# A change to a kernel

A Trainium2 kernel in raw Bass. Each change is traced through the code before it is run; then its result is given, and at the end why.

## The inputs

From the reference program:

~~~python
kernel_name = 'mk_flamingo_gated_d2_seqx_r8_64de3c'
~~~

The reference program's inputs, by name, type and shape:

~~~text
x: float32 [2, 256, 128]
ctx_1024: float32 [2, 512, 128]
g_xattn: float32 [2]
g_ffn: float32 [2]
L0_xattn_Wq: float32 [128, 128]
L0_xattn_bq: float32 [128]
L0_xattn_Wk: float32 [128, 128]
L0_xattn_bk: float32 [128]
L0_xattn_Wv: float32 [128, 128]
L0_xattn_bv: float32 [128]
L0_xattn_Wo: float32 [128, 128]
L0_xattn_bo: float32 [128]
L0_ffn_gate_w: float32 [8, 128]
L0_ffn_ln_w: float32 [128]
L0_ffn_ln_b: float32 [128]
L0_ffn_fc1s: float32 [8, 512, 128]
L0_ffn_b1s: float32 [8, 512]
L0_ffn_fc2s: float32 [8, 128, 512]
L0_ffn_b2s: float32 [8, 128]
L1_xattn_W_Q: float32 [128, 128]
L1_xattn_b_Q: float32 [128]
L1_xattn_W_K: float32 [128, 128]
L1_xattn_b_K: float32 [128]
L1_xattn_W_V: float32 [128, 128]
L1_xattn_b_V: float32 [128]
L1_xattn_W_O: float32 [128, 128]
L1_xattn_b_O: float32 [128]
L1_ffn_router_w: float32 [16, 128]
L1_ffn_gate_up_proj: float32 [16, 128, 256]
L1_ffn_down_proj: float32 [16, 128, 128]
L1_ffn_shared_gate_w: float32 [512, 128]
L1_ffn_shared_up_w: float32 [512, 128]
L1_ffn_shared_down_w: float32 [128, 512]
~~~

## The kernel

This version passes the check below. Parts that the changes do not touch are left out, as marked.

~~~python
from contextlib import ExitStack
import concourse.bass as bass
from concourse import mybir
P = 128
D = 128
NB = 2
SQ = 256
SK = 512
T = NB * SQ
NT = T // P
KC = SK // P
H = 16
DH = D // H
EPS = 1e-5
SCALE = DH ** -0.5
E0 = 8
CAP0 = T // E0
FF0 = 512
FC0 = FF0 // P
PR0 = E0 * CAP0 // P
HE = 2 * E0
HT = T // 2
MEMBER = 256
E1 = 16
F1 = 128
WIN = 128
LAST = T - WIN
PLACES = T + WIN
WIDE = PLACES + WIN
PC1 = PLACES // P
MORE = T // WIN
SF = 512
SFC = SF // P
TERMS = [(i, j) for i in range(3) for j in range(3)]
NROW = len(TERMS) * DH
GH = 4
ZROW = 64
MROW = 96
KROWS = MROW + 2 * GH
HPE = 8
NG = H // GH
UNITS = NB * NG
C_VEC = 0
V_BQ, V_BK, V_BV, V_LNW, V_LNB, V_BQ1, V_BK1, V_BV1 = range(8)
C_B1 = 8
C_GATE = C_B1 + E0 * FC0
C_ROUT = C_GATE + E0
C_END = C_ROUT + E1
K_ID = 0
K_HE = K_ID + P
K_HS = K_HE + H
K_RANK = K_HS + H
K_WSEL = K_RANK + E1
K_TRI = K_WSEL + PR0 * 3 * E0
K_IOTA = K_TRI + P
K_ONE = K_IOTA + CAP0
K_END = K_ONE + P
LN_ORDER = [0, 1, 4, 2, 3]
def ln_done(k, i):
    return LN_ORDER.index(k) * NT + i + 1
ALU = mybir.AluOpType
ACT = mybir.ActivationFunctionType
AX_X = mybir.AxisListType.X
# ... lines 64 to 67 left out
def build(nc, x, small, consts, selq, onerows, gates, rows, ctxT, w0, w1, fc1T, fc2, b2, shGU, shD, gateup, down, kscr, qscr, out):
    with ExitStack() as ctx:
        def sb(name, shape, dt=F32):
            return ctx.enter_context(nc.sbuf_tensor(name, shape, dt))
        def sem(name):
            return ctx.enter_context(nc.semaphore(name))
        bank = ctx.enter_context(nc.psum_tensor("bank", [P, 8, 512], F32))
        krows = kscr.rearrange("p k s -> (p k) s").rearrange("(j d h) s -> j d h s", j=3, d=DH)
        qrows = nc.dram_tensor("q_rows", (3, DH, H, SQ), BF16).ap()
        x_sb = sb("x_sb", [P, NT, D])
        small_sb = sb("small_sb", [P, C_END])
        const_sb = sb("const_sb", [P, K_END])
        gates_sb = sb("gates_sb", [P, 4])
        rows_sb = sb("rows_sb", [1, 2, D])
        ctxT_sb = sb("ctxT_sb", [D, NB * SK])
        w0_sb = sb("w0_sb", [P, 4, D])
# ... lines 84 to 91 left out
        def vec(n):
            return small_sb[:, C_VEC + n:C_VEC + n + 1]
        arena = sb("arena", [P, 6 * NT * SK])
        def at(pos, n, pattern, dt=F32, **k):
            v = arena[:, pos:pos + n]
            return (v.bitcast(dt) if dt is not F32 else v).rearrange(pattern, **k)
        def view(n, pattern, **k):
            return at(n * NT * SK, NT * SK, pattern, **k)
# ... lines 100 to 115 left out
        selq_bf = sb("selq_bf", [P, 3, HPE, NROW], BF16)
# ... lines 117 to 119 left out
        zeros_bf = quiet[:, 0:P]
        bvcol = sb("bvcol", [P, 2, P])
        bias = sb("bias", [P, 2, D])
# ... lines 123 to 128 left out
        def late_view(at, n, pattern, dt=F32, **k):
            v = late[:, at:at + n]
            return (v.bitcast(dt) if dt is not F32 else v).rearrange(pattern, **k)
# ... lines 132 to 181 left out
        probs1 = arena[:, 0:2 * GH * KC * SQ].rearrange("p (n c q) -> p n c q", n=2 * GH, c=KC)
# ... lines 183 to 188 left out
        oh = sb("oh", [P, NT, E1], BF16)
        count = sb("count", [P, E1])
# ... lines 191 to 195 left out
        placed = sb("placed", [P, NT, E1])
        place = sb("place", [P, NT])
        starts_int = sb("starts_int", [1, 1 + E1], I32)
        general_int = sb("general_int", [1, E1 * MORE], I32)
        most = sb("most", [1, 1])
# ... lines 201 to 214 left out
        L = {n: sem("load_" + n) for n in ("x", "small", "const", "const_b", "gates", "rows", "ctx", "selq", "selq_up", "w0", "w0_b", "ctx_b", "w1", "fc1", "fc2",
                                           "b2", "sh", "gu", "down")}
        S = {n: sem(n) for n in (
# ... lines 218 to 231 left out
        LN_MV = sem("ln_meanvar")
        LN_RS = sem("ln_rstd")
        RES = sem("residual")
        LN_N = sem("ln_normed")
        FIRSTB = [6, 2, 3, 4]
        PACKB = [None, None, 2, 3, 4, 5, 2, 3]
        TAILT, TAILO = 7, (6, 7)
        SHB = [2, 4, 0, 6]
        SELB = [2, 2, 3, 3, 4]
        SUMB = 5
        FINB = [2, 3, 6, 7]
        SCB = [6, 7, 0, 1]
        SUMB1 = [6] * (UNITS - 1) + [2]
        ROWB = [6, 7, 4, 5]
        HIDB = [0, 1, 6, 7]
# ... lines 247 to 294 left out
        def _(pool):
# ... lines 296 to 300 left out
            def link(ins):
                gc[0] += 1
                ins.then_inc(S["gchain"], 1)
                pool.wait_ge(S["gchain"], gc[0])
            link(pool.memset(minus_half[:], -0.5))
            def ln_rstd(k, i):
                pool.wait_ge(LN_MV, ln_done(k, i + 1))
                pool.tensor_scalar(rstd[:, k, i:i + 2].unsqueeze(2), meanvar[:, k, i:i + 2, 1:2], EPS, None, ALU.add)\
                    .then_inc(S["gchain"], 1)
                gc[0] += 1
                pool.wait_ge(S["gchain"], gc[0])
                pool.tensor_tensor(rstd[:, k, i:i + 2], rstd[:, k, i:i + 2], minus_half[:, i:i + 2], ALU.pow)\
                    .then_inc(LN_RS, 2)
            def residual_bias(l, src):
                pool.wait_ge(S["tanh_done"], 1)
                pool.wait_ge(S["bias_sb"], l + 1)
                link(pool.tensor_scalar(gbias[:, l, :], bias[:, l, :], tanhg[:, l:l + 1], None, ALU.mult))
                if l:
                    pool.wait_ge(RES, (1 + 1) * NT)
                for i in range(NT):
                    pool.tensor_tensor(xb_sb[:, i, :], src[:, i, :], gbias[:, l, :], ALU.add).then_inc(S["xb"], 1)
# ... lines 322 to 327 left out
            link(pool.tensor_scalar(member[:], ident, float(-MEMBER), None, ALU.mult))
            pool.tensor_tensor(tri_member[:], member[:], const_sb[:, K_TRI:K_TRI + P], ALU.add).then_inc(S["consts_bf"], 1)
            pool.tensor_scalar(iota_bf[:], const_sb[:, K_IOTA:K_IOTA + CAP0], float(-MEMBER - 1), None, ALU.add)\
                .then_inc(S["consts_bf"], 1)
            hs = const_sb[:, K_HS:K_HS + H]
            pool.tensor_copy(va0[:, :, :, DH:DH + 1], hs.unsqueeze(1).unsqueeze(3).to_broadcast([P, NB * KC, H, 1]))
            for b in range(NB):
                pool.wait_ge(S["v0_sb"], b + 1)
                pool.tensor_tensor(va0[:, b * KC:(b + 1) * KC, :, 0:DH],
                                   v0[:, b, :].rearrange("p (c h d) -> p c h d", c=KC, h=H),
                                   hs.unsqueeze(1).unsqueeze(3).to_broadcast([P, KC, H, DH]), ALU.mult)\
                    .then_inc(S["va0_sb"], KC)
            residual_bias(0, x_sb)
            for i in (0, 2):
# ... lines 342 to 345 left out
            link(pool.tensor_scalar(minus_mean[:].unsqueeze(2), meanvar[:, 4, :, 0:1], -1.0, None, ALU.mult))
            pool.tensor_tensor(minus_mean[:], minus_mean[:], rstd[:, 4, :], ALU.mult).then_inc(S["yn_shift"], 1)
            pool.wait_ge(S["score_sb"], 1)
            pool.wait_ge(S["k1_hi"], NB)
# ... lines 350 to 365 left out
            for i in range(NT):
                if i == 0:
                    link(pool.tensor_scalar(xg[:], normed[1][:], tanhg[:, 2:3], None, ALU.mult))
                pool.tensor_tensor(xg[:, i, :], xg[:, i, :], res[0][:, i, :], ALU.add).then_inc(S["xg_sb"], 1)
            pool.wait_ge(S["kept_sb"], 1)
            pool.wait_ge(L["b2"], 16)
# ... lines 372 to 386 left out
            for i in (0, 2):
                ln_rstd(3, i)
            pool.wait_ge(S["s1_ps"], UNITS * GH)
            pool.iota(iota_places, [[1, PLACES]], base=0, channel_multiplier=0,
                      allow_small_or_imprecise_dtypes=True).then_inc(S["iota_places_set"], 1)
            pool.memset(zT[:, PLACES:WIDE], 0.0).then_inc(S["iota_places_set"], 1)
            pool.wait_ge(S["sigma_sb"], 1)
            for i in range(NT):
# ... lines 395 to 401 left out
        def _(pe):
            def mm(o, lhsT, rhs, start=True, stop=True, **k):
                return pe.matmul(o, lhsT, rhs, start=start, stop=stop, **k)
            def transpose(o, src, n=P):
                return pe.transpose(o, src, ident[0:n, 0:n])
            def keep_running(n, at_bank, at=0):
                for _ in range(n):
                    mm(bank[:, at_bank, at:T], zeros_bf, selq_bf[:].rearrange("p k h r -> p (k h r)")[:, at:T])
            def normed0_turned(i):
                pe.wait_ge(LN_N, 0 * NT + i + 1)
                transpose(bank[:, 4 + i // 2 * 2, i % 2 * P:(i % 2 + 1) * P], normed[0][:, i, :]).then_inc(S["nT0_ps"], 1)
            def keys0(b):
                mm(bank[:, b, :], w0_sb[:, 1, :], ctxT_sb[:, b * SK:(b + 1) * SK]).then_inc(S["k0_ps"], 1)
            def queries0(half):
                pe.wait_ge(S["nT0_sb"], 2 * half + 2)
                mm(bank[:, 2 + half, 0:SQ], w0_sb[:, 0, :], normedT[0][:, 2 * half:2 * half + 2, :].rearrange("p i t -> p (i t)"))\
                    .then_inc(S["q0_ps"], 2)
            def scores0(i):
                pe.wait_ge(S["k0_sb"], i // 2 + 1)
                pe.wait_ge(S["q0_sb"], i + 1)
                mm(bank[:, 4 + i, :], q0T[:, i, :], k0[:, i // 2, :]).then_inc(S["sc0_ps"], 1)
            def values0(b):
                for c in range(b * KC, (b + 1) * KC):
                    mm(bank[:, 2 + b, (c % KC) * P:(c % KC + 1) * P], ctxT_sb[:, c * P:(c + 1) * P],
                       w0_sb[:, 2, :]).then_inc(S["v0_ps"], 1)
            def probs0_turned(i):
                pe.wait_ge(S["probs0_sb"], i + 1)
                if i == 0:
                    pe.wait_ge(S["bias_sb"], 1)
                if i >= 2:
                    pe.wait_ge(S["v0_sb"], i - 1)
                for c in range(KC):
                    ins = transpose(bank[:, i, c * P:(c + 1) * P], probs0[:, i, c * P:(c + 1) * P])
                ins.then_inc(S["p0T_ps"], 1)
            def weighted0(i):
                pe.wait_ge(S["p0T_sb"], i + 1)
                pe.wait_ge(S["va0_sb"], KC * (i // 2 + 1))
                for c in range(KC):
                    ins = mm(bank[:, 4 + i, 0:H * (DH + 1)], probs0T[:, i, c * P:(c + 1) * P],
                             va0[:, (i // 2) * KC + c, :, :], start=c == 0, stop=c == KC - 1)
                ins.then_inc(S["pv0_ps"], 1)
            def attention0_turned(i):
                pe.wait_ge(S["att0"], i + 1)
                transpose(bank[:, i, 0:P], att[0][:, i, :, :]).then_inc(S["attT0_ps"], 1)
            def project0(i):
                pe.wait_ge(S["attT0_sb"], i + 1)
                mm(bank[:, 4 + i, 0:D], attT[0][:, i, :], w0_sb[:, 3, :]).then_inc(S["o0_ps"], 1)
            pe.wait_ge(S["quiet_set"], 1)
            for _ in range(11):
# ... lines 451 to 466 left out
            pe.wait_ge(L["w0_b"], 16)
            values0(0)
            scores0(3)
            pe.wait_ge(S["bvcol_set"], 2)
            pe.wait_ge(L["rows"], 16)
            pe.wait_ge(L["const_b"], 16)
            mm(bank[:, 0, 0:D], bvcol[:, 0, :], w0_sb[:, 3, :], stop=False)
            mm(bank[:, 0, 0:D], const_sb[0:1, K_ONE:K_ONE + P], rows_sb[0:1, 0, :], start=False).then_inc(S["bias_ps"], 1)
            probs0_turned(0)
            values0(1)
            probs0_turned(1)
            weighted0(0)
            probs0_turned(2)
            weighted0(1)
# ... lines 481 to 510 left out
            mm(bank[:, 6, 0:D], bvcol[:, 1, :], w1_sb[:, 3, :], stop=False)
            mm(bank[:, 6, 0:D], const_sb[0:1, K_ONE:K_ONE + P], rows_sb[0:1, 1, :], start=False).then_inc(S["bias_ps"], 1)
            pe.wait_ge(L["selq"], 16)
            keep_running(16, 7)
            pe.wait_ge(S["bias_sb"], 2)
            pe.wait_ge(S["edge_sb"], 1)
            transpose(bank[:, 6, 0:HE], edge[:].to_broadcast([HE, P]), HE).then_inc(S["edge_ps"], 1)
            keep_running(1, 7)
            mm(bank[:, 7, 0:T], zeros_bf, selq_bf[:].rearrange("p k h r -> p (k h r)")[:, 0:T], stop=False)
            def all_before(o, mask, k, n):
                mm(o.rearrange("p (i e) -> p i e", e=E0), ones_bf[:], mask[:, k, :].unsqueeze(1).to_broadcast([P, n, E0]),
                   start=False, stop=False)
# ... lines 523 to 533 left out
            def count_before(pb, mask, n):
                for i in range(NT):
                    o = bank[:, pb, i * n:(i + 1) * n]
                    for k in range(i):
                        mm(o, ones_bf[:], mask[:, k, :], start=k == 0, stop=False)
                    ins = mm(o, tri_bf[:], mask[:, i, :], start=i == 0)
                return ins
# ... lines 541 to 555 left out
            pe.wait_ge(S["k1_sb"], NB)
            pe.wait_ge(S["va1_sb"], NB * KC)
            for i in range(NT):
                for c in range(PR0):
# ... lines 560 to 564 left out
            def hidden_rows(c):
                if c == 3:
                    pe.wait_ge(S["kept_sb"], 1)
                for u in range(2):
                    e = 2 * c + u
                    ins = mm(bank[u * CAP0:(u + 1) * CAP0, ROWB[c], :], yT[:, e * CAP0:(e + 1) * CAP0], fc1T_sb[:, e, :])
                ins.then_inc(S["fc1_ps"], 1)
            def hidden_turned(c):
                pe.wait_ge(S["fc1_sb"], c + 1)
                if c < 2:
                    pe.wait_ge(S["sel0T_sb"], c + 1)
                for f in range(FC0):
                    ins = transpose(bank[:, HIDB[c], f * P:(f + 1) * P], hid_rows[:, c, f * P:(f + 1) * P])
                ins.then_inc(S["hid_ps"], 1)
            def expert_out(c):
                pe.wait_ge(S["hidg_sb"], c + 1)
                if c < 2:
                    pe.wait_ge(S["sel0T_sb"], c + 3)
                for f in range(FC0):
                    for u in range(2):
                        ins = mm(bank[u * CAP0:(u + 1) * CAP0, 2 + c, 0:D], hidg[:, c, u, f, :],
                                 fc2_sb[:, 2 * c + u, f, :], start=f == 0, stop=f == FC0 - 1)
                ins.then_inc(S["fc2_ps"], 1)
# ... lines 588 to 601 left out
            for i in range(NT):
# ... lines 603 to 605 left out
                ins.then_inc(S["sc_ps"], 1)
            def normed2_turned(i, at_bank, col):
                pe.wait_ge(LN_N, 2 * NT + i + 1)
                return transpose(bank[:, at_bank, col:col + P], normed[2][:, i, :])
# ... lines 610 to 620 left out
            def next_ring():
                n = ring[0]
                ring[0] += 1
                before = [k for k in range(n) if RING_BANK[k] == RING_BANK[n]]
                if not before:
                    pass
                elif RING[before[-1]][0] == "max":
                    pe.wait_ge(S["mrow_sb"], RING[before[-1]][1] + 1)
                else:
                    pe.wait_ge(S["ring_free"], READ[before[-1]])
                return RING_BANK[n]
            def pack_part(h, part, at_bank, col):
                pick = selq_bf if h < HPE else selq_up
                return mm(bank[0:NROW, at_bank, col:col + SQ], pick[:, part, h % HPE, :], q3[:, part, 0:SQ],
                          start=part == 0, stop=part == 2)
            def pack_q(pair):
                if PACKB[pair] == 5:
                    pe.wait_ge(S["q1_sb"], NT)
                elif pair - 4 >= 2:
                    pe.wait_ge(S["qpack_sb"], 2 * (pair - 4) + 2)
                else:
                    pe.wait_ge(S["qpack_sb"], FIRSTB.index(PACKB[pair]) + 1)
                for h in (2 * pair, 2 * pair + 1):
                    for part in range(3):
                        ins = pack_part(h, part, PACKB[pair], (h % 2) * SQ)
                ins.then_inc(S["qp_ps"], 2)
            def raw_scores(u, j, qt):
                b, g = divmod(u, NG)
                h = g * GH + j
                r = next_ring()
                mm(bank[:, r, :], qpack[0:NROW, b, h, qt * P:(qt + 1) * P], kpack[0:NROW, h, b * SK:(b + 1) * SK])\
                    .then_inc(S["ring_full"], 1)
            def max_rows(u):
                r = next_ring()
                pe.wait_ge(S["minus_max_set"], u + 1)
                for qt in range(2):
                    ins = mm(bank[MROW:KROWS, r, qt * P:(qt + 1) * P],
                             minus_max[:, u % 2, qt, :, :].rearrange("p k j -> p (k j)"), ident_bf[:])
                ins.then_inc(S["mrow_ps"], 1)
            def scores(u, j):
# ... lines 661 to 663 left out
                if n >= 2:
                    pe.wait_ge(S["probs1_sb"], n - 1)
                else:
                    pe.wait_ge(S["qpack_sb"], H)
# ... lines 668 to 672 left out
                    s0 = b * SK + kc * P
                    ins = mm(bank[:, 2 + 2 * (n % 2) + kc // 2, (kc % 2) * SQ:(kc % 2 + 1) * SQ],
                             kpack[0:KROWS, h, s0:s0 + P], qpack[0:KROWS, b, h, :])
                ins.then_inc(S["s1_ps"], 1)
            def weighted(u, kc):
                b, g = divmod(u, NG)
                if kc == 0:
                    pe.wait_ge(S["probs1_sb"], (u + 1) * GH)
                    if u == 0:
                        pe.wait_ge(S["qpack_sb"], 1)
                    elif SUMB1[u] == SUMB1[u - 1]:
                        pe.wait_ge(S["outT1_sb"], u)
                for j in range(GH):
                    ins = mm(bank[32 * j:32 * j + DH + 1, SUMB1[u], 0:SQ], va1[:, b * KC + kc, g * GH + j, :],
                             probs1[:, (u % 2) * GH + j, kc, :], start=kc == 0, stop=kc == KC - 1)
                if kc == KC - 1:
                    ins.then_inc(S["pv1_ps"], 1)
            def out_rows(u):
                pe.wait_ge(S["outT1_sb"], u + 1)
                r = next_ring()
                for qt in range(2):
                    ins = transpose(bank[:, r, qt * P:(qt + 1) * P], outT1[:, u % 2, qt * P:(qt + 1) * P])
                ins.then_inc(S["ring_full"], 1)
# ... lines 696 to 751 left out
            for i in (2, 3):
                mm(bank[:, TAILO[i - 2], 0:D], attT[1][:, i, :], w1_sb[:, 3, :]).then_inc(S["o1_ps"], 1)
            def shared_gate_up(f, k, tokens):
                return mm(bank[:, SHB[f] + k, tokens], shGU_sb[:, k, f * P:(f + 1) * P],
                          normedT[3][:].rearrange("p i t -> p (i t)")[:, tokens])
            pe.wait_ge(L["sh"], 32)
            pe.wait_ge(S["probs1_sb"], UNITS * GH)
            for f in range(3):
                for k in range(2):
                    shared_gate_up(f, k, slice(0, SQ))
            keep_running(6, 1, SQ)
            for i in (2, 3):
                pe.wait_ge(LN_N, 3 * NT + i + 1)
# ... lines 765 to 769 left out
            pe.wait_ge(L["sh"], 32)
            def shared_in(f):
                for k in range(2):
                    ins = shared_gate_up(f, k, slice(SQ if f < 3 else 0, T))
                ins.then_inc(S["shg_ps"], 1)
            gate_ps, up_ps, down_ps = (bank[:, b:b + 2, :].rearrange("p b n -> p (b n)") for b in (0, 6, 2))
            def no_window(at_bank):
                for w, n in ((0, T), (1, WIDE - T)):
                    mm(bank[:, at_bank + w, 0:n], zeros_bf, selq_bf[:].rearrange("p k h r -> p (k h r)")[:, 0:n])
            def gate_up(e, at):
                for k, o in ((0, gate_ps), (1, up_ps)):
                    ins = mm(o[:, bass.ds(at, WIN)], gateup_sb[:, e, k * F1:(k + 1) * F1], zT[:, bass.ds(at, WIN)])
                return ins
            def project(e, at):
                return mm(down_ps[:, bass.ds(at, WIN)], down_sb[:, e, :], hid1[:, bass.ds(at, WIN)])
            def shared_down(i):
                for f in range(SFC):
                    ins = mm(bank[:, SUMB, i * P:(i + 1) * P], shh[:, f, i * P:(i + 1) * P], shD_sb[:, f, :],
                             start=f == 0, stop=f == SFC - 1)
                return ins
            def routed(over):
                def general(one):
                    for e in range(E1):
                        for k in range(MORE):
                            n = e * MORE + k
                            one(e, pe.value_load(general_int[0:1, n:n + 1], min_val=0, max_val=PLACES))
                def sel1_turned(i, chunks):
                    for c in chunks:
                        ins = pe.transpose(bank[:, SELB[c], :].bitcast(BF16)[:, (c % 2) * T + i * P:(c % 2) * T + (i + 1) * P],
                                           sel1[:, i, c * P:(c + 1) * P], ident_bf[:])
                    return ins
                def gathered(at_bank, col, tokens, part):
                    for i in range(NT):
                        ins = mm(bank[:, at_bank, col:col + tokens.stop - tokens.start], zn3[:, part, i, :], sel1[:, i, tokens],
                                 start=i == 0 and part == 0, stop=i == NT - 1 and part == 2)
                    return ins
                pe.wait_ge(S["shh_sb"], 1)
                for i in range(NT):
                    pe.wait_ge(S["sel1_sb"], i + 1)
                    ins = sel1_turned(i, range(PC1 - 1))
                ins.then_inc(S["sel1T_ps"], 1)
                pe.wait_ge(S["shh_sb"], 2)
                pe.wait_ge(S["zn_p"], 1)
                gathered(5, 0, slice(0, T), 0)
                for i in range(NT):
                    ins = sel1_turned(i, (PC1 - 1,))
                ins.then_inc(S["sel1T_ps"], 1)
                pe.wait_ge(S["zn_p"], 2)
                gathered(5, 0, slice(0, T), 1)
                pe.wait_ge(S["zn_p3"], 1)
                gathered(5, 0, slice(0, T), 2).then_inc(S["zT_ps"], 1)
                pe.wait_ge(S["shh_sb"], 3)
                no_window(0)
                pe.wait_ge(S["sel1T_sb"], PC1)
                for part in range(3):
                    ins = gathered(4, T // 2, slice(T, PLACES), part)
                ins.then_inc(S["zT_ps"], 1)
                pe.wait_ge(S["shh_sb"], SFC)
                no_window(6)
                pe.wait_ge(L["gu"], 32)
                pe.wait_ge(S["zT_sb"], 2)
                pe.wait_ge(S["iota_places_set"], 2)
                for e in range(E1 - 1):
                    gate_up(e, first[e])
                if over:
                    pe.wait_ge(S["general_set"], 1)
                    general(gate_up)
                gate_up(E1 - 1, first[E1 - 1]).then_inc(S["gu_ps"], 1)
                no_window(2)
                shared_down(0)
                shared_down(1)
                pe.wait_ge(L["down"], 16)
                pe.wait_ge(S["hid1_sb"], 1)
                for e in range(E1 - 1):
                    project(e, first[e])
                if over:
                    general(project)
                project(E1 - 1, first[E1 - 1]).then_inc(S["down_ps"], 1)
# ... lines 848 to 881 left out
        def _(act):
            act.dma_start(const_sb[:, 0:K_RANK], consts[:, 0:K_RANK]).then_inc(L["const"], 16)
            act.dma_start(w0_sb[:, 0:2, :], w0[:, 0:2, :]).then_inc(L["w0"], 16)
            act.dma_start(w0_sb[:, 2:4, :], w0[:, 2:4, :]).then_inc(L["w0_b"], 16)
            act.wait_ge(S["quiet_set"], 1)
            act.activation(tanhg[:, 0:1], quiet[:, 0:1], ACT.Tanh)
            def copies(ps, sbs, dst, src):
                for i in range(NT):
                    act.wait_ge(S[ps], i + 1)
                    act.copy(dst(i), src(i)).then_inc(S[sbs], 1)
            act.wait_ge(L["small"], 16)
            for half in range(2):
# ... lines 894 to 897 left out
                act.activation(q0T[:, 2 * half:2 * half + 2, :].rearrange("p i t -> p (i t)"), bank[:, 2 + half, 0:SQ],
                               ACT.Identity, bias=vec(V_BQ)).then_inc(S["q0_sb"], 2)
            act.wait_ge(L["gates"], 16)
            act.activation(tanhg[:], gates_sb[:], ACT.Tanh).then_inc(S["tanh_done"], 1)
            def probabilities(i):
                act.wait_ge(S["shift0"], i + 1)
                act.activation(probs0[:, i, :], shifted[:, i, :], ACT.Exp, scale=SCALE).then_inc(S["probs0_sb"], 1)
            def probs0_copied(i):
                act.wait_ge(S["p0T_ps"], i + 1)
                act.copy(probs0T[:, i, :], bank[:, i, :]).then_inc(S["p0T_sb"], 1)
            def attention0_copied(i):
                act.wait_ge(S["attT0_ps"], i + 1)
                act.copy(attT[0][:, i, :], bank[:, i, 0:P]).then_inc(S["attT0_sb"], 1)
            def values0_copied(b):
                act.wait_ge(S["v0_ps"], (b + 1) * KC)
                act.copy(v0[:, b, :], bank[:, 2 + b, :]).then_inc(S["v0_sb"], 1)
            probabilities(0)
            probabilities(1)
            values0_copied(0)
            act.wait_ge(S["bias_ps"], 1)
            act.copy(bias[:, 0, :], bank[:, 0, 0:D]).then_inc(S["bias_sb"], 1)
            probabilities(2)
            probs0_copied(0)
            values0_copied(1)
            probabilities(3)
            probs0_copied(1)
            probs0_copied(2)
# ... lines 925 to 936 left out
            act.wait_ge(S["sh0"], 1)
            act.activation(ex[:], ex[:], ACT.Exp).then_inc(S["ex0"], 1)
            act.wait_ge(L["const"], 16)
            act.wait_ge(L["const_b"], 16)
            act.copy(tri_bf[:], const_sb[:, K_TRI:K_TRI + P]).then_inc(S["consts_bf"], 1)
            act.copy(ones_bf[:], const_sb[:, K_ONE:K_ONE + P]).then_inc(S["consts_bf"], 1)
            act.copy(ident_bf[:], ident).then_inc(S["consts_bf"], 1)
            act.wait_ge(S["yn_shift"], 1)
            for i in range(NT):
                act.wait_ge(LN_N, 1 * NT + i + 1)
                act.activation(yn[:, i, :], normed[1][:, i, :], ACT.Identity, bias=minus_mean[:, i:i + 1],
                               scale=rstd[:, 4, i:i + 1]).then_inc(S["yn_sb"], 1)
            act.wait_ge(S["yn_sb"], NT)
            act.copy(yn3[:, 0, :, :], yn[:]).then_inc(S["yn_p"], 1)
# ... lines 951 to 956 left out
            for c in range(NB * KC):
                act.wait_ge(S["v1_ps"], KC * (c // KC + 1))
                act.copy(va1[:, c, :, 0:DH], bank[:, 2 + c // KC, (c % KC) * P:(c % KC + 1) * P]
                         .rearrange("p (h d) -> p h d", d=DH)).then_inc(S["va1_sb"], 1)
            act.wait_ge(S["bias_ps"], 2)
            act.copy(bias[:, 1, :], bank[:, 6, 0:D]).then_inc(S["bias_sb"], 1)
            act.wait_ge(S["sel0T_ps"], NT)
            for c in range(PR0):
# ... lines 965 to 976 left out
            def pack_head(h):
                act.wait_ge(S["qp_ps"], h + 1)
                act.copy(qpack[0:NROW, 0, h, :], bank[0:NROW, FIRSTB[h], 0:SQ]).then_inc(S["qpack_sb"], 1)
            def pack(pair):
                act.wait_ge(S["qp_ps"], 2 * pair + 2)
                act.copy(qpack[0:NROW, 0, 2 * pair:2 * pair + 2, :],
                         bank[0:NROW, PACKB[pair], :].rearrange("p (h t) -> p h t", h=2)).then_inc(S["qpack_sb"], 2)
            act.activation(sig[:, 0, :], gates_sb[:], ACT.Exp)
            for h in range(GH):
                pack_head(h)
            act.wait_ge(S["nT2_ps"], NT)
            act.copy(normedT[2][:, 2:4, :].rearrange("p i t -> p (i t)"), bank[:, 5, 0:SQ]).then_inc(S["nT2_sb"], 2)
            for s in range(UNITS + 5):
                for j in range(GH):
# ... lines 991 to 996 left out
                        act.copy(outT1[:, u % 2, :], bank[:, SUMB1[u], 0:SQ]).then_inc(S["outT1_sb"], 1)
                    n = s * GH + j - SCORE_LAG
                    if 0 <= n < UNITS * GH:
                        act.wait_ge(S["s1_ps"], n + 1)
                        if n // GH >= 2:
                            act.wait_ge(S["pv1_ps"], n // GH - 1)
                        act.activation(probs1[:, n % (2 * GH), :, :],
                                       bank[:, 2 + 2 * (n % 2):4 + 2 * (n % 2), :], ACT.Exp, scale=SCALE)\
                            .then_inc(S["probs1_sb"], 1)
                    if j == max_slot(s) and 0 <= s - 1 < UNITS:
                        u = s - 1
                        act.wait_ge(S["mrow_ps"], u + 1)
                        b, g = divmod(u, NG)
                        r = RING_BANK[RING.index(("max", u))]
                        act.copy(qpack[MROW:KROWS, b, g * GH:(g + 1) * GH, :],
                                 bank[MROW:KROWS, r, 0:SQ].unsqueeze(1).to_broadcast([2 * GH, GH, SQ]))\
                            .then_inc(S["mrow_sb"], 1)
                    if (s, j) == (0, 1):
                        act.wait_ge(S["q1_ps"], NT)
                        act.activation(q1[:, SQ:], bank[:, 5, 0:SQ], ACT.Identity, bias=vec(V_BQ1)).then_inc(S["q1_sb"], 2)
                    if 2 + s * GH + j < H // 2:
                        pack(2 + s * GH + j)
# ... lines 1019 to 1030 left out
            act.wait_ge(S["mx16_sb"], 1)
            act.activation(sig[:, 0, :], mx16[:], ACT.Exp, scale=-1.0).then_inc(S["sig_e"], 1)
            def shared_gate(f):
                act.wait_ge(S["shg_ps"], f + 1)
                act.activation(sgate[:, f, :], bank[:, SHB[f], :], ACT.Silu).then_inc(S["shg_sb"], 1)
            def sel1_copied(c):
                act.copy(sel1T[:, c, :], bank[:, SELB[c], :].bitcast(BF16)[:, (c % 2) * T:(c % 2 + 1) * T])\
                    .then_inc(S["sel1T_sb"], 1)
            shared_gate(0)
            shared_gate(1)
# ... lines 1041 to 1065 left out
        def _(dve):
            chain = [0]
            def link(ins):
                chain[0] += 1
                ins.then_inc(S["vchain"], 1)
                dve.wait_ge(S["vchain"], chain[0])
            def ln_stats(k, i, src):
                link(dve.bn_stats(stats[:, k, i, :], src))
                dve.bn_aggr(meanvar[:, k, i, :], stats[:, k, i, :]).then_inc(LN_MV, 1)
            def ln_apply(k, i):
                dve.wait_ge(LN_RS, ln_done(k, i))
                dve.tensor_scalar(normed[k][:, i, :], ln_in[k][:, i, :], meanvar[:, k, i, 0:1], rstd[:, k, i:i + 1],
                                  ALU.subtract, ALU.mult).then_inc(LN_N, 1)
            dve.memset(quiet[:], 0.0).then_inc(S["quiet_set"], 1)
            link(dve.memset(top[:], 0.0))
# ... lines 1081 to 1085 left out
            def masked_keys(b):
                dve.wait_ge(S["k0_ps"], b + 1)
                dve.scalar_tensor_tensor(
                    out=k0[:, b, :].rearrange("p (j h) -> p j h", h=H),
                    in0=bank[:, b, :].rearrange("p (j h) -> p j h", h=H), scalar=vec(V_BK),
                    in1=he.unsqueeze(1).to_broadcast([P, SK // H, H]), op0=ALU.add, op1=ALU.mult)\
                    .then_inc(S["k0_sb"], 1)
# ... lines 1093 to 1095 left out
            for l, v in ((0, V_BV), (1, V_BV1)):
                dve.tensor_copy(bvcol[:, l, :], vec(v).to_broadcast([P, P])).then_inc(S["bvcol_set"], 1)
            dve.wait_ge(L["const"], 16)
            masked_keys(0)
# ... lines 1100 to 1109 left out
            def attention0(i):
                dve.wait_ge(S["pv0_ps"], i + 1)
                pv = bank[:, 4 + i, 0:H * (DH + 1)].rearrange("p (h d) -> p h d", d=DH + 1)
                link(dve.reciprocal(rden0[:, i, :].unsqueeze(2), pv[:, :, DH:DH + 1]))
                dve.tensor_tensor(att[0][:, i, :, :], pv[:, :, 0:DH],
                                  rden0[:, i, :].unsqueeze(2).to_broadcast([P, H, DH]), ALU.mult).then_inc(S["att0"], 1)
            def residual0(i):
                dve.wait_ge(S["o0_ps"], i + 1)
                dve.wait_ge(S["xb"], i + 1)
                dve.scalar_tensor_tensor(out=res[0][:, i, :], in0=bank[:, 4 + i, 0:D], scalar=tanhg[:, 0:1],
                                         in1=xb_sb[:, i, :], op0=ALU.mult, op1=ALU.add).then_inc(RES, 1)
                dve.wait_ge(RES, 0 * NT + i + 1)
                ln_stats(1, i, res[0][:, i, :])
# ... lines 1123 to 1128 left out
            def stats_again(i):
                dve.wait_ge(LN_N, 1 * NT + i + 1)
                ln_stats(4, i, normed[1][:, i, :])
# ... lines 1132 to 1182 left out
            def rows_out(c):
                dve.wait_ge(S["fc1_ps"], c + 1)
                dve.tensor_copy(hid_rows[:, c, :], bank[:, ROWB[c], :]).then_inc(S["fc1_sb"], 1)
            def hidden(c):
                dve.wait_ge(S["hid_ps"], c + 1)
                dve.tensor_tensor(
                    hid[:, c, :, :, :].rearrange("p u f s -> p f u s"),
                    bank[:, HIDB[c], :].rearrange("p (f u s) -> p f u s", f=FC0, u=2),
                    small_sb[:, C_B1 + 2 * FC0 * c:C_B1 + 2 * FC0 * (c + 1)].rearrange("p (u f) -> p f u", u=2).unsqueeze(3)
                    .to_broadcast([P, FC0, 2, CAP0]), ALU.add).then_inc(S["hid_sb"], 1)
# ... lines 1193 to 1205 left out
            for i in range(NT):
                dve.wait_ge(S["sc_ps"], i + 1)
                dve.wait_ge(S["xg_sb"], i + 1)
                dve.scalar_tensor_tensor(out=res[1][:, i, :], in0=bank[:, SCB[i], 0:D], scalar=tanhg[:, 2:3],
                                         in1=xg[:, i, :], op0=ALU.mult, op1=ALU.add).then_inc(RES, 1)
                dve.wait_ge(RES, 1 * NT + i + 1)
                ln_stats(2, i, res[1][:, i, :])
# ... lines 1213 to 1218 left out
            dve.wait_ge(S["q1_ps"], 2)
            dve.tensor_scalar(by_tile(q3[:, 0, t]), q_ps, vec(V_BQ1), None, ALU.add).then_inc(S["q3_sb"], 1)
            dve.wait_ge(S["q3_sb"], 1)
            dve.scalar_tensor_tensor(out=by_tile(q1r[:, t]), in0=q_ps, scalar=vec(V_BQ1), in1=by_tile(q3[:, 0, t]),
                                     op0=ALU.add, op1=ALU.subtract).then_inc(S["q1_sb"], 2)
            dve.wait_ge(S["q1_sb"], 2)
            dve.tensor_copy(q3[:, 1, t], q1r[:, t]).then_inc(S["q3_sb"], 1)
# ... lines 1226 to 1229 left out
            def residual3(i):
                dve.wait_ge(S["o1_ps"], max(i + 1, 2))
                dve.wait_ge(S["xb"], NT + i + 1)
                o = bank[:, 1, (2 + i) * P:(3 + i) * P] if i < 2 else bank[:, TAILO[i - 2], 0:D]
                dve.scalar_tensor_tensor(out=res[2][:, i, :], in0=o, scalar=tanhg[:, 1:2],
                                         in1=xb_sb[:, i, :], op0=ALU.mult, op1=ALU.add).then_inc(RES, 1)
                dve.wait_ge(RES, 2 * NT + i + 1)
                ln_stats(3, i, res[2][:, i, :])
            high_at = {}
            def unit_max(u):
                b, g = divmod(u, NG)
                return mx1[:, b * 2:b * 2 + 2, g * GH:(g + 1) * GH]
            def max_high(u):
                dve.wait_ge(S["ring_free"], MAXED[u])
                if u >= 2:
                    dve.wait_ge(S["mrow_ps"], u - 1)
                dve.tensor_scalar(minus_max[:, u % 2, :, 0, :], unit_max(u), -1.0, None, ALU.mult).then_inc(S["vchain"], 1)
                chain[0] += 1
                high_at[u] = chain[0]
            def max_low(u):
                dve.wait_ge(S["vchain"], high_at[u])
                dve.scalar_tensor_tensor(out=minus_max[:, u % 2, :, 1, :], in0=unit_max(u), scalar=-1.0,
                                         in1=minus_max[:, u % 2, :, 0, :], op0=ALU.mult, op1=ALU.subtract)\
                    .then_inc(S["minus_max_set"], 1)
# ... lines 1254 to 1289 left out
            rank = const_sb[:, K_RANK:K_RANK + E1].unsqueeze(1).to_broadcast([P, NT, E1])
            dve.tensor_reduce(mx16[:], lg1, AX_X, ALU.max).then_inc(S["mx16_sb"], 1)
            dve.wait_ge(S["mx16_sb"], 1)
            link(dve.tensor_tensor(eq16[:], lg1, mx16[:].unsqueeze(2).to_broadcast([P, NT, E1]), ALU.is_equal))
# ... lines 1294 to 1299 left out
            dve.reciprocal(sig[:, 2, :], sig[:, 1, :]).then_inc(S["sigma_sb"], 1)
            def shared_hidden(f):
                dve.wait_ge(S["shg_sb"], f + 1)
                dve.tensor_tensor(shh[:, f, :], bank[:, SHB[f] + 1, :], sgate[:, f, :], ALU.mult)\
                    .then_inc(S["shh_sb"], 1)
            dve.wait_ge(S["count_ps"], 1)
            link(dve.tensor_copy(count[:], bank[:, 7, NT * E1:(NT + 1) * E1]))
            link(dve.tensor_tensor_scan(upto[:], const_sb[:, K_ONE:K_ONE + E1], count[:], 0.0, ALU.mult, ALU.add))
            link(dve.tensor_tensor(start[:], upto[:], count[:], ALU.subtract))
            link(dve.tensor_scalar(start_moved[:], start[:], float(LAST), float(WIN), ALU.is_gt, ALU.mult))
            link(dve.tensor_tensor(start[:], start[:], start_moved[:], ALU.add))
            link(dve.tensor_tensor(placed[:], bank[:, 7, 0:NT * E1].rearrange("p (i e) -> p i e", e=E1),
                                   start[:].unsqueeze(1).to_broadcast([P, NT, E1]), ALU.add))
            link(dve.tensor_tensor(placed[:], placed[:], oh[:], ALU.mult))
            link(dve.tensor_reduce(place[:], placed[:], AX_X, ALU.add))
            link(dve.tensor_reduce(most[:], count[0:1, :], AX_X, ALU.max))
            link(dve.tensor_copy(starts_int[:, 0:1], most[:]))
            dve.tensor_copy(starts_int[:, 1:1 + E1], start[0:1, :]).then_inc(S["starts_set"], 1)
            dve.wait_ge(S["iota_places_set"], 1)
            for i in range(NT):
                dve.tensor_scalar(sel1[:, i, :], iota_places, place[:, i:i + 1], None, ALU.is_equal)\
                    .then_inc(S["sel1_sb"], 1)
            for f in range(SFC):
                shared_hidden(f)
            link(dve.tensor_tensor(last_start[:], start[:], count[:], ALU.add))
            link(dve.tensor_scalar(last_start[:], last_start[:], float(-WIN), None, ALU.add))
            for k in range(MORE):
                link(dve.scalar_tensor_tensor(out=clipped[:], in0=start[0:1, :], scalar=float(k * WIN),
                                              in1=last_start[0:1, :], op0=ALU.add, op1=ALU.min))
                set_k = dve.tensor_tensor(general_int[0:1, k:E1 * MORE:MORE], clipped[:], start[0:1, :], ALU.max)
                if k == MORE - 1:
# ... lines 1331 to 1337 left out
            for i in range(NT):
                dve.scalar_tensor_tensor(out=xs[:, i, :], in0=bank[:, SUMB, i * P:(i + 1) * P], scalar=tanhg[:, 3:4],
                                         in1=res[2][:, i, :], op0=ALU.mult, op1=ALU.add).then_inc(S["xs_sb"], 1)
            for i in range(NT):
                dve.wait_ge(S["final_ps"], i + 1)
                dve.wait_ge(S["xs_sb"], i + 1)
                dve.scalar_tensor_tensor(out=res[3][:, i, :], in0=bank[:, FINB[i], 0:D], scalar=tanhg[:, 3:4],
                                         in1=xs[:, i, :], op0=ALU.mult, op1=ALU.add).then_inc(S["res3"], 1)
SCORE_LAG = 2 * GH - 1
VALUE_LAG = 3 * GH - 1
OUT_SLOT = 1
def max_slot(s):
    return 1 if s < UNITS else 0
def ring_items():
    items = []
    for s in range(UNITS + 5):
        for j in range(GH):
            if s < UNITS:
                items += [("score", s, j, 0), ("score", s, j, 1)]
            if j == max_slot(s) and 0 <= s - 1 < UNITS:
                items.append(("max", s - 1))
            if j == OUT_SLOT and 0 <= s - 4 < UNITS:
                items.append(("out", s - 4))
    return items
RING = ring_items()
RING_BANK = [(7, 0, 1)[n % 3] for n in range(len(RING))]
LAST_SCORE = RING.index(("score", UNITS - 1, GH - 1, 1))
SPARE_FROM = max(n for n in range(LAST_SCORE + 1) if RING_BANK[n] == 1)
RING_BANK[LAST_SCORE + 1:] = [(7, 0)[n % 2] for n in range(len(RING) - LAST_SCORE - 1)]
FIRST_ATT, FIRST_OUT, FIRST_NORM = (UNITS, 1), (UNITS, 3), (UNITS + 1, 3)
READ = [sum(it[0] != "max" for it in RING[:n + 1]) for n in range(len(RING))]
MAXED = [READ[RING.index(("score", u, GH - 1, 1))] for u in range(UNITS)]
OUT_ITEM = [READ[RING.index(("out", u))] for u in range(UNITS)]
def kernel(**a):
# ... lines 1372 to 1388 left out
    consts = np.concatenate(
        [np.eye(P, dtype=f32), (p[:, None] // DH == heads).astype(f32), (p[:, None] % H == heads).astype(f32),
         np.tile(np.arange(E1, 0, -1, dtype=f32), (P, 1)), wsel.reshape(P, -1),
         (p[:, None] < p[None, :]).astype(f32), np.tile(np.arange(1, CAP0 + 1, dtype=f32), (P, 1)),
# ... lines 1393 to 1399 left out
    arrays = {
        "x": tiles, "small": small, "consts": consts, "selq": selq, "onerows": np.ones((2, H, NB * SK), mybir.dt.np(BF16)),
        "gates": np.tile(np.concatenate([a["g_xattn"], a["g_ffn"]]), (P, 1)),
# ... lines 1403 to 1416 left out
    for name, v in arrays.items():
        feed[f"in_{name}"] = np.ascontiguousarray(v)
        aps[name] = nc.dram_tensor(f"in_{name}", v.shape, mybir.dt.from_np(v.dtype), kind="ExternalInput").ap()
    kscr = nc.dram_tensor("k_parts", (P, 3, NB * SK), BF16).ap()
    qscr = nc.dram_tensor("q_parts", ((H - HPE) * DH, 3, T), BF16).ap()
    out = nc.dram_tensor("out", (P, NT, D), F32, kind="ExternalOutput").ap()
# ... lines 1423 to 1427 left out
~~~

## The check

Each version is built for the chip and then run in the instruction-level simulator with its race detector on. The run must end, and the outputs must be finite and agree with the reference within bounds. A version can fail by a data race, a semaphore race, a deadlock, NaN or inf, wrong values, a read of memory that it has not written, or a refusal by the build. The simulator fills memory that was never written with NaN and refuses most reads of bytes that still belong to an earlier tile.

## Change 1, to the kernel above

~~~diff
--- before.py
+++ after.py
@@ -426,7 +426,7 @@
                        w0_sb[:, 2, :]).then_inc(S["v0_ps"], 1)
             def probs0_turned(i):
                 pe.wait_ge(S["probs0_sb"], i + 1)
-                if i == 0:
+                if i == 1:
                     pe.wait_ge(S["bias_sb"], 1)
                 if i >= 2:
                     pe.wait_ge(S["v0_sb"], i - 1)
@@ -470,8 +470,8 @@
             pe.wait_ge(S["bvcol_set"], 2)
             pe.wait_ge(L["rows"], 16)
             pe.wait_ge(L["const_b"], 16)
-            mm(bank[:, 0, 0:D], bvcol[:, 0, :], w0_sb[:, 3, :], stop=False)
-            mm(bank[:, 0, 0:D], const_sb[0:1, K_ONE:K_ONE + P], rows_sb[0:1, 0, :], start=False).then_inc(S["bias_ps"], 1)
+            mm(bank[:, 1, 0:D], bvcol[:, 0, :], w0_sb[:, 3, :], stop=False)
+            mm(bank[:, 1, 0:D], const_sb[0:1, K_ONE:K_ONE + P], rows_sb[0:1, 0, :], start=False).then_inc(S["bias_ps"], 1)
             probs0_turned(0)
             values0(1)
             probs0_turned(1)
@@ -676,6 +676,8 @@
                 ins.then_inc(S["s1_ps"], 1)
             def weighted(u, kc):
                 b, g = divmod(u, NG)
+                if u == UNITS - 1 and kc == KC // 2:
+                    pe.wait_ge(S["probs1_sb"], LAST_HEAD + 3)
                 if kc == 0:
                     pe.wait_ge(S["probs1_sb"], (u + 1) * GH)
                     if u == 0:
@@ -755,7 +757,7 @@
                 return mm(bank[:, SHB[f] + k, tokens], shGU_sb[:, k, f * P:(f + 1) * P],
                           normedT[3][:].rearrange("p i t -> p (i t)")[:, tokens])
             pe.wait_ge(L["sh"], 32)
-            pe.wait_ge(S["probs1_sb"], UNITS * GH)
+            pe.wait_ge(S["probs1_sb"], LAST_HEAD + 3)
             for f in range(3):
                 for k in range(2):
                     shared_gate_up(f, k, slice(0, SQ))
@@ -773,9 +775,6 @@
                     ins = shared_gate_up(f, k, slice(SQ if f < 3 else 0, T))
                 ins.then_inc(S["shg_ps"], 1)
             gate_ps, up_ps, down_ps = (bank[:, b:b + 2, :].rearrange("p b n -> p (b n)") for b in (0, 6, 2))
-            def no_window(at_bank):
-                for w, n in ((0, T), (1, WIDE - T)):
-                    mm(bank[:, at_bank + w, 0:n], zeros_bf, selq_bf[:].rearrange("p k h r -> p (k h r)")[:, 0:n])
             def gate_up(e, at):
                 for k, o in ((0, gate_ps), (1, up_ps)):
                     ins = mm(o[:, bass.ds(at, WIN)], gateup_sb[:, e, k * F1:(k + 1) * F1], zT[:, bass.ds(at, WIN)])
@@ -818,14 +817,11 @@
                 gathered(5, 0, slice(0, T), 1)
                 pe.wait_ge(S["zn_p3"], 1)
                 gathered(5, 0, slice(0, T), 2).then_inc(S["zT_ps"], 1)
-                pe.wait_ge(S["shh_sb"], 3)
-                no_window(0)
                 pe.wait_ge(S["sel1T_sb"], PC1)
                 for part in range(3):
                     ins = gathered(4, T // 2, slice(T, PLACES), part)
                 ins.then_inc(S["zT_ps"], 1)
-                pe.wait_ge(S["shh_sb"], SFC)
-                no_window(6)
+                pe.wait_ge(S["shh_sb"], SFC + 2)
                 pe.wait_ge(L["gu"], 32)
                 pe.wait_ge(S["zT_sb"], 2)
                 pe.wait_ge(S["iota_places_set"], 2)
@@ -835,9 +831,9 @@
                     pe.wait_ge(S["general_set"], 1)
                     general(gate_up)
                 gate_up(E1 - 1, first[E1 - 1]).then_inc(S["gu_ps"], 1)
-                no_window(2)
                 shared_down(0)
                 shared_down(1)
+                pe.wait_ge(S["shh_sb"], SFC + 3)
                 pe.wait_ge(L["down"], 16)
                 pe.wait_ge(S["hid1_sb"], 1)
                 for e in range(E1 - 1):
@@ -915,7 +911,7 @@
             probabilities(1)
             values0_copied(0)
             act.wait_ge(S["bias_ps"], 1)
-            act.copy(bias[:, 0, :], bank[:, 0, 0:D]).then_inc(S["bias_sb"], 1)
+            act.copy(bias[:, 0, :], bank[:, 1, 0:D]).then_inc(S["bias_sb"], 1)
             probabilities(2)
             probs0_copied(0)
             values0_copied(1)
@@ -981,6 +977,10 @@
                 act.wait_ge(S["qp_ps"], 2 * pair + 2)
                 act.copy(qpack[0:NROW, 0, 2 * pair:2 * pair + 2, :],
                          bank[0:NROW, PACKB[pair], :].rearrange("p (h t) -> p h t", h=2)).then_inc(S["qpack_sb"], 2)
+            def exponentials(n, kcs):
+                scores_ps = bank[:, 2 + 2 * (n % 2):4 + 2 * (n % 2), :].rearrange("p b (c q) -> p (b c) q", c=2)
+                act.activation(probs1[:, n % (2 * GH), kcs, :], scores_ps[:, kcs, :], ACT.Exp, scale=SCALE)\
+                    .then_inc(S["probs1_sb"], 1)
             act.activation(sig[:, 0, :], gates_sb[:], ACT.Exp)
             for h in range(GH):
                 pack_head(h)
@@ -1000,9 +1000,14 @@
                         act.wait_ge(S["s1_ps"], n + 1)
                         if n // GH >= 2:
                             act.wait_ge(S["pv1_ps"], n // GH - 1)
-                        act.activation(probs1[:, n % (2 * GH), :, :],
-                                       bank[:, 2 + 2 * (n % 2):4 + 2 * (n % 2), :], ACT.Exp, scale=SCALE)\
-                            .then_inc(S["probs1_sb"], 1)
+                        if n < LAST_HEAD - 1:
+                            exponentials(n, slice(0, KC))
+                        elif n == LAST_HEAD - 1:
+                            exponentials(n, slice(0, KC // 2))
+                        else:
+                            exponentials(n, slice(0, KC // 2))
+                            exponentials(n - 1, slice(KC // 2, KC))
+                            exponentials(n, slice(KC // 2, KC))
                     if j == max_slot(s) and 0 <= s - 1 < UNITS:
                         u = s - 1
                         act.wait_ge(S["mrow_ps"], u + 1)
@@ -1310,17 +1315,27 @@
             link(dve.tensor_tensor(start[:], start[:], start_moved[:], ALU.add))
             link(dve.tensor_tensor(placed[:], bank[:, 7, 0:NT * E1].rearrange("p (i e) -> p i e", e=E1),
                                    start[:].unsqueeze(1).to_broadcast([P, NT, E1]), ALU.add))
-            link(dve.tensor_tensor(placed[:], placed[:], oh[:], ALU.mult))
-            link(dve.tensor_reduce(place[:], placed[:], AX_X, ALU.add))
             link(dve.tensor_reduce(most[:], count[0:1, :], AX_X, ALU.max))
             link(dve.tensor_copy(starts_int[:, 0:1], most[:]))
             dve.tensor_copy(starts_int[:, 1:1 + E1], start[0:1, :]).then_inc(S["starts_set"], 1)
+            link(dve.tensor_tensor(placed[:], placed[:], oh[:], ALU.mult))
+            link(dve.tensor_reduce(place[:], placed[:], AX_X, ALU.add))
             dve.wait_ge(S["iota_places_set"], 1)
             for i in range(NT):
                 dve.tensor_scalar(sel1[:, i, :], iota_places, place[:, i:i + 1], None, ALU.is_equal)\
                     .then_inc(S["sel1_sb"], 1)
-            for f in range(SFC):
+            def no_window(at_bank):
+                dve.memset(bank[:, at_bank:at_bank + 2, :].rearrange("p b n -> p (b n)")[:, 0:WIDE], 0.0)\
+                    .then_inc(S["shh_sb"], 1)
+            for f in range(3):
                 shared_hidden(f)
+            dve.wait_ge(S["shh_sb"], 3)
+            no_window(0)
+            shared_hidden(3)
+            dve.wait_ge(S["shh_sb"], 5)
+            no_window(6)
+            dve.wait_ge(S["sel1T_sb"], PC1)
+            no_window(2)
             link(dve.tensor_tensor(last_start[:], start[:], count[:], ALU.add))
             link(dve.tensor_scalar(last_start[:], last_start[:], float(-WIN), None, ALU.add))
             for k in range(MORE):
@@ -1343,6 +1358,7 @@
                 dve.wait_ge(S["xs_sb"], i + 1)
                 dve.scalar_tensor_tensor(out=res[3][:, i, :], in0=bank[:, FINB[i], 0:D], scalar=tanhg[:, 3:4],
                                          in1=xs[:, i, :], op0=ALU.mult, op1=ALU.add).then_inc(S["res3"], 1)
+LAST_HEAD = UNITS * GH - 1
 SCORE_LAG = 2 * GH - 1
 VALUE_LAG = 3 * GH - 1
 OUT_SLOT = 1
~~~

### Trace

1. The hunks, in order.
 - `probs0_turned`: the `bias_sb` wait moves from i == 0 to i == 1.
 - The layer-0 bias matmuls go to bank 1 instead of bank 0; the matching `act.copy` follows later in the diff.
 - `weighted`: a new wait `probs1_sb >= LAST_HEAD + 3` for the last unit at kc == 2.
 - The wait before `shared_gate_up` rises to the same value.
 - The PE's `no_window` and its three calls go, with waits `shh_sb` 3 and `SFC`; new waits are `SFC + 2` and `SFC + 3`.
 - ACT: `exponentials` splits the last two heads into halves.
 - DVE: `starts_set` comes earlier, `place` later; `no_window` becomes memsets of banks 0-1, 6-7, 2-3 counted on `shh_sb`.
 - `LAST_HEAD` is a new module constant.

2. Constants: NB=2, NG=4, UNITS=8, GH=4, so LAST_HEAD=31. KC=4, SQ=256, T=512, WIN=128, PLACES=640, WIDE=768, SFC=4, PC1=5. `LAST_HEAD` is assigned at module level below `build` and is read only when `build` is called, as `SCORE_LAG` is.

3. Bank 1 for the bias: is its previous content consumed? `keys0(1)` wrote bank 1 and `masked_keys(1)` reads it, incrementing `k0_sb`. Just before the bias matmuls, `scores0(3)` waits `k0_sb >= 3 // 2 + 1 = 2`, so that read is complete. Bank 0's reader was covered by the same count, so `probs0_turned(0)` may write bank 0 without a bias wait. `probs0_turned(1)` writes bank 1 and now waits `bias_sb >= 1`, after the ACT copy of `bank[:, 1, 0:D]`. The reader's bank follows the writer's.

4. Could the ACT and PE queues block each other there? ACT runs `probabilities(0)`, `(1)`, `values0_copied(0)`, then waits `bias_ps 1`. PE issues the bias matmuls after `values0(0)` and `scores0(3)`, neither needing anything ACT does after that wait. PE then needs `probs0_sb` 1 and 2, which ACT has posted before, and `bias_sb` 1, which follows at once. No cycle appears.

5. Exponentials, counts by hand. Heads n=0..29 give 30 increments. n=30 does kc 0-1 only: 31. n=31 does its own kc 0-1 (32), then kc 2-3 of n=30 (33), then kc 2-3 of n=31 (34). The total of 34 equals LAST_HEAD+3. All come from ACT in order.

6. Does `weighted(7, ...)` read unfinished probabilities? At kc == 0 it waits (7+1)*4 = 32: heads 28 and 29 complete, first halves of 30 and 31 written. It reads slots 4..7, kc 0 and 1 only. At kc == 2 it waits 34. Every read has its writer behind it.

7. Bank reuse during the split. n=30 is even, so its scores are in banks 2 and 3; n=31 is in banks 4 and 5. SUMB1[7] is 2, so `weighted(7, 0)` writes bank 2 while ACT still reads the second half of n=30. Which bank is that half? `scores_ps` merges (b c) with c=2, so kcs 2:4 is the whole second bank, 3. Bank 2 holds kc 0-1 of n=30, finished at count 31, below the 32 waited for. The Trainium skill says collision is per bank and quadrant, so bank 3 beside bank 2 is clean. `scores(31)` waits 30, which is the completion of n=29 in banks 4-5. `shared_gate_up` writes banks 2-5 and bank 0/1 after 34, so no exponential is still reading. Other uses of these banks or of `probs1`'s bytes in left-out lines cannot be checked.

8. Shapes: out `probs1[:, slot, kcs, :]` is [128, 2, 256] or [128, 4, 256], and the input slice is the same. The merge of b (step 512) and c (step 256, count 2) is uniform. Legal for ACT reading PSUM.

9. Deadlock in the split? ACT reaches n=31 at loop time 38 and needs `s1_ps 32` and `pv1_ps >= 6`. With VALUE_LAG 11, unit 7 starts at time 39, so unit 5 is already behind it. All three increments precede anything that needs unit 7.

10. DVE reordering. `starts_set` now fires before `place` is made. The bank-7 reads (`count`, `placed`) still precede it and are linked, so a waiter taking bank 7 on that signal would be safe. `placed` times `oh` and the reduce stay linked, and `sel1` follows the linked `place`. The printed readers of `place` are on DVE only.

11. Memsets: counts. `shared_hidden(0..2)` give 3; wait 3; `no_window(0)` gives 4; `shared_hidden(3)` gives 5; wait 5; `no_window(6)` gives 6; wait `sel1T_sb >= 5`; `no_window(2)` gives 7. PE's waits for 1 and 2 keep their meaning. SFC+2=6 covers banks 0, 1, 6, 7 and all four `shh` slices for `shared_down`; SFC+3=7 covers banks 2-3 before `project`.

12. Do the memsets hit live data? Banks 0-1 hold f=2: ACT reads bank 0 before posting `shg_sb` (the `sgate` producer count), and DVE's wait is on `shg_ps`, not on that count.

13. Step 12 needs care: the printed line is `dve.wait_ge(S["shg_sb"], f + 1)`, and ACT increments `shg_sb` after its Silu, so the ACT read of bank SHB[f] is finished. DVE's own bank SHB[f]+1 read is closed by its `shh_sb` wait. Banks 6-7 for f=3 are closed the same way with count 5, and the older bank-7 reads were linked. Banks 2-3: f=0 is closed by `shh_sb`, and the `sel1T` copies by `sel1T_sb >= 5`, each copy incrementing after its read. PE's earlier writes lie behind the semaphores that let those readers run.

14. Does the wait on `sel1T_sb` in DVE make a cycle? The copies need PE's `sel1_turned`, which needs `sel1_sb` 4 and `shh_sb` 2, both already posted by DVE. PE's old need of `shh_sb 3` in that path is gone. `general_set` and `hid1` come later and are not needed by the transposes. ACT's order among its left-out lines is unseen.

15. Does zero by memset work as zero by matmul? `gate_up` and `project` use `mm` with start=True, so they overwrite their 128 columns whatever bits remain; VectorE writes leave the bits alone. The untouched columns hold the float zeros, and 0:768 covers WIDE. Window starts above 384 move by 128 to beyond 512, so none crosses a bank. fp32 memset into PSUM is a legal 4-byte VectorE write.

16. Removed waits: `shh_sb 3` before `gathered(4, ...)` served banks 0-1 only; that gather writes bank 4, columns 256-383, freed by `shh_sb 2`, beside the bf16 chunk 4 in columns 0-255 with `sel1T_sb 5` waited.

17. Weighing: no fault was found. The riskiest new access is the PE write of bank 2 in `weighted(7, 0)` during the delayed exponentials, closed by the count 32 and by the second halves lying in banks 3 and 5. The next is `no_window(2)`, closed by `dve.wait_ge(S["sel1T_sb"], PC1)`. The remaining doubt is in left-out waiters on `probs1_sb`, `shh_sb` and `starts_set`. The forecast is a pass.

Verdict before the run: it passes the check (chance of passing: 87 in 100).

### Result

The version passed the check. It also gave the right result on a Trainium2 chip.

## Why change 1 passed

A near version failed with a data race:

~~~text
PsumBankConflict: PSUM bank conflict (core 0): PE WRITE(bank) and the earlier DVE READ(bank) both use PSUM bank 7, partitions 0-31, and nothing orders them: the earlier instruction is DVE instruction #251 and engine PE is only synchronized with DVE instructions through #250.
Prior Instruction I-6472 : DVE TensorTensor out=[dt.float32@placed_set:[[64, 128], [1, 64]]] in=[dt.float32@bank_set+3584:[[4096, 128], [1, 64]], dt.float32@start_set:[[16, 128], [0, 4], [1, 16]]] op=AluOpType.add  update:S[vchain]++1
[cut]
~~~

From that version to this one:

~~~diff
--- before.py
+++ after.py
@@ -1314,9 +1314,9 @@
             link(dve.tensor_scalar(start_moved[:], start[:], float(LAST), float(WIN), ALU.is_gt, ALU.mult))
             link(dve.tensor_tensor(start[:], start[:], start_moved[:], ALU.add))
+            link(dve.tensor_tensor(placed[:], bank[:, 7, 0:NT * E1].rearrange("p (i e) -> p i e", e=E1),
+                                   start[:].unsqueeze(1).to_broadcast([P, NT, E1]), ALU.add))
             link(dve.tensor_reduce(most[:], count[0:1, :], AX_X, ALU.max))
             link(dve.tensor_copy(starts_int[:, 0:1], most[:]))
             dve.tensor_copy(starts_int[:, 1:1 + E1], start[0:1, :]).then_inc(S["starts_set"], 1)
-            link(dve.tensor_tensor(placed[:], bank[:, 7, 0:NT * E1].rearrange("p (i e) -> p i e", e=E1),
-                                   start[:].unsqueeze(1).to_broadcast([P, NT, E1]), ALU.add))
             link(dve.tensor_tensor(placed[:], placed[:], oh[:], ALU.mult))
             link(dve.tensor_reduce(place[:], placed[:], AX_X, ALU.add))
@@ -1330,6 +1330,8 @@
             for f in range(3):
                 shared_hidden(f)
+            dve.wait_ge(S["shh_sb"], 3)
             no_window(0)
             shared_hidden(3)
+            dve.wait_ge(S["shh_sb"], 5)
             no_window(6)
             dve.wait_ge(S["sel1T_sb"], PC1)
~~~

The easiest place to break is the early `starts_set`. Two DVE reads of PSUM bank 7 precede it: `count[:], bank[:, 7, NT * E1:(NT + 1) * E1]` and the `placed` add over `bank[:, 7, 0:NT * E1]`. Only work on SBUF, the `oh` product and the `place` reduce, moved behind the increment. Both bank-7 reads are linked, so they finish before `starts_set` is posted.

The near version put that `placed` add after the `starts_int` copy that posts `starts_set`. Its message names this add, DVE #251, against a PE write of bank 7, with PE synchronized only through #250. #250 is likely the `starts_int` copy, and the PE write is likely `shared_gate_up` for f = 3, whose `SHB[3] + 1` is bank 7; the PE instruction is cut and the wait stands in left-out lines. Here the add comes before the increment, so that signal covers it.

The rule is the message's: another engine's access to a bank must be ordered after an earlier read. The Trainium skill agrees that two engines on one bank and quadrant at once raise a collision. The waits on `shh_sb` 3 and 5 also differ, but the message does not concern them; their absence alone was not run.

The trace in hindsight. Step 10 decided it: "bank-7 reads (`count`, `placed`) still precede it and are linked", which is what the near version lacked.

Step 12 is false: "DVE's wait is on `shg_ps`, not on that count". `shared_hidden` has `dve.wait_ge(S["shg_sb"], f + 1)`; step 13 corrects it. Step 14's "PE's old need of `shh_sb 3` in that path is gone" is false about the path: that wait stood after both `sel1T_ps` increments, so it never delayed the transposes. Its list of needs is also incomplete: before the last chunk's transposes PE has `pe.wait_ge(S["zn_p"], 1)`, whose producer is in left-out lines.

Step 9's start of unit 7 at time 39 rested on an unprinted use of `VALUE_LAG`. Steps 7 and 14 left unseen bank users and ACT order open. The pass, and the right result on the chip, show no failure from these in the runs made.

To carry over. When a semaphore increment is moved earlier in an engine's stream, list the PSUM reads that then fall behind it; any read of a bank that the waiter will write on that signal alone must stay ahead of the increment and be complete before it.
